# A change to a kernel

A Trainium2 kernel in raw Bass. Each change is traced through the code before it is run; then its result is given, and at the end why.

## The inputs

From the reference program:

~~~python
kernel_name = 'mk_adj_preln_d4_adj_512_fc15c1'
~~~

The reference program's inputs, by name, type and shape:

~~~text
x: float32 [64, 256, 512]
adj: float32 [64, 256, 256]
L0_gnn_W: float32 [512, 512]
L0_gnn_a: float32 [1024, 1]
L1_gnn_kernel: float32 [512, 512]
L1_gnn_bias: float32 [512]
L2_gnn_kernel: float32 [512, 512]
L3_gnn_W: float32 [512, 1024]
~~~

## The kernel

This version passes the check below. Parts that the changes do not touch are left out, as marked.

~~~python
from contextlib import ExitStack
import concourse.bass as bass
from concourse import mybir
F32 = mybir.dt.float32
F32R = mybir.dt.float32r
ALU = mybir.AluOpType
ACT = mybir.ActivationFunctionType
AX = mybir.AxisListType
P = 128
LAYERS = 4
STREAMS = 4
MASKED = -9000000000000000.0
SLOPE = 0.2
LN_EPS = 1e-5
DEG_EPS = 1e-6
class Schedule:
    def __init__(self, graphs):
        self.graphs = graphs
        self.turns = graphs // STREAMS
        self.rounds = LAYERS * self.turns + STREAMS - 1
        self.steps = STREAMS * self.rounds
        self.span = STREAMS * LAYERS
        self.first, self.last = -3, self.steps
        self.loop_at = self.span + STREAMS
        whole = next(k for k in range(self.span, self.steps) if not self.valid(k))
        self.loops = (whole - 3 - self.loop_at) // self.span
    def valid(self, k):
        s, r = k % STREAMS, k // STREAMS
        return 0 <= k < self.steps and 0 <= r - s < LAYERS * self.turns
    def layer(self, k):
        return (k // STREAMS - k % STREAMS) % LAYERS if self.valid(k) else None
    def graph(self, k):
        s, r = k % STREAMS, k // STREAMS
        return STREAMS * ((r - s) // LAYERS) + s
    def count(self, k, layers=range(LAYERS)):
        return sum(self.layer(i) in layers for i in range(k + 1) if self.valid(i))
class Step:
    def __init__(self, plan, k, turn):
        self.plan, self.k, self.turn = plan, k, turn
        self.valid, self.layer = plan.valid(k), plan.layer(k)
        self.stream = k % STREAMS
        self.odd = k % 2
        self.g0 = plan.graph(k) if self.valid else None
# ... lines 44 to 52 left out
    def graph(self, ahead=0):
        g = self.g0 + ahead
        return g if self.turn is None else g + STREAMS * self.turn
    def done(self, back=0, layers=range(LAYERS), per=1, part=None):
        def value_at(k):
            k -= back
            if part is None:
                return per * self.plan.count(k, layers)
            return per * self.plan.count(k - 1, layers) + (part + 1 if self.plan.layer(k) in layers else 0)
        return self.affine(value_at)
    def done_by_last(self, layer, per=1):
        def value_at(k):
            before = [i for i in range(k) if self.plan.layer(i) == layer]
            return per * self.plan.count(before[-1]) if before else 0
        return self.affine(value_at)
def gnn_kernel(nc, x, adj, adj_t, w_all, w0_t, a_cols, bias, out):
    G, N, F = x.shape
    NT = N // P
    FT = F // P
    HALF = FT // NT
    plan = Schedule(G)
    L0, L1, L2, L3 = (0,), (1,), (2,), (3,)
    NW = 5
    DOTS = 2 * NT
    with ExitStack() as ctx:
        def sb(name, shape, dt=F32):
            return ctx.enter_context(nc.sbuf_tensor(name, shape, dt))
        def sem(name):
            return ctx.enter_context(nc.semaphore(name))
        w_hi = sb("w_hi", [P, NW, FT, F], F32R)
        w_lo = sb("w_lo", [P, NW, FT, F], F32R)
        v_rows = sb("v_rows", [P, 2, F])
        bias_rows = sb("bias_rows", [P, F])
        ident = sb("ident", [P, P])
        minus_half, ones, ln_eps, minus_one = (sb(n, [P, NT]) for n in ("minus_half", "ones", "ln_eps", "minus_one"))
        carrier = sb("carrier", [P, 1])
        a_sb = sb("a_sb", [P, 2, FT])
        xs = sb("xs", [P, STREAMS, NT, F])
        a_raw = sb("a_raw", [P, STREAMS, NT, N])
        a_hi = sb("a_hi", [P, STREAMS, NT, N], F32R)
# ... lines 93 to 98 left out
        x_in = sb("x_in", [P, 2, NT, F])
        a_rows = sb("a_rows", [P, NT, N])
# ... lines 101 to 106 left out
        t_mean = sb("t_mean", [P, FT, N])
        ht_hi = sb("ht_hi", [P, FT, N], F32R)
        ht_lo = sb("ht_lo", [P, FT, N], F32R)
        recip_rows = sb("recip_rows", [P, N])
        act_out = sb("act_out", [P, 2, NT, F])
        scores = sb("scores", [P, NT, N])
        mask_add = sb("mask_add", [P, NT, N])
# ... lines 114 to 128 left out
        T = ctx.enter_context(nc.psum_tensor("T", [P, FT, N], F32))
        O = ctx.enter_context(nc.psum_tensor("O", [P, 2, NT, F], F32))
        X = ctx.enter_context(nc.psum_tensor("X", [P, 2, F], F32))
        wh_rows = X[:, 0, 0:N]
        recip_psum = X[:, 0, 0:N]
        stage = [xs[:, NT * b:NT * b + NT].rearrange("p s n f -> p (s n) f") for b in range(2)]
        stage_in = [sem(f"stage_in{b}") for b in range(2)]
        consts_in = sem("consts_in")
        x_loaded = [sem(f"x_loaded{b}") for b in range(2)]
        a_loaded = [sem(f"a_loaded{s}") for s in range(STREAMS)]
        rows_loaded = sem("rows_loaded")
        out_stored = [sem(f"out_stored{b}") for b in range(2)]
        w_hi_ready, w_lo_ready = sem("w_hi_ready"), sem("w_lo_ready")
        v_psum_ready, v_ready = sem("v_psum_ready"), sem("v_ready")
        ident_zero, ident_ready, columns_ready = sem("ident_zero"), sem("ident_ready"), sem("columns_ready")
        t_ready, o_ready = sem("t_ready"), sem("o_ready")
        wh_rows_ready, recip_psum_ready, ht_psum_ready = sem("wh_rows_ready"), sem("recip_psum_ready"), sem("ht_psum_ready")
# ... lines 146 to 153 left out
        wh_ready, mask_ready, scores_ready, masked_ready, neg_ready, exp_ready, s_rec_ready, p_hi_ready, p_lo_ready = (
            sem("wh_ready"), sem("mask_ready"), sem("scores_ready"), sem("masked_ready"), sem("neg_ready"),
            sem("exp_ready"), sem("s_rec_ready"), sem("p_hi_ready"), sem("p_lo_ready"))
        t_hi_ready, t_lo_ready, t_mean_ready, recip_rows_ready, ht_hi_ready, ht_lo_ready = (
            sem("t_hi_ready"), sem("t_lo_ready"), sem("t_mean_ready"), sem("recip_rows_ready"),
            sem("ht_hi_ready"), sem("ht_lo_ready"))
        exp_out_ready, elu_neg_ready, affine_ready, relu_ready, dve_finished, elu_ready = (
            sem("exp_out_ready"), sem("elu_neg_ready"), sem("affine_ready"), sem("relu_ready"),
            sem("dve_finished"), sem("elu_ready"))
        def periods(eng):
            for j in range(plan.first, plan.loop_at):
                yield lambda k, j=j: Step(plan, j + k, None)
            with eng.Fori(0, plan.loops) as turn:
                for j in range(plan.loop_at, plan.loop_at + plan.span):
                    yield lambda k, j=j: Step(plan, j + k, turn)
            for j in range(plan.loop_at + plan.span * plan.loops, plan.last + 2):
                yield lambda k, j=j: Step(plan, j + k, None)
        def wait(eng, semaphore, value):
            if isinstance(value, int) and value <= 0:
                return
            eng.wait_ge(semaphore, value)
        def tiles(dram, g):
            return dram[g].rearrange("(m p) f -> p m f", p=P)
        def graph_turn(step, every, ahead=0):
            return step.affine(lambda k: 16 * ((plan.graph(k) + ahead) // every + 1))
        def free_act_out(eng, k):
            wait(eng, elu_ready, k.done(2, layers=L0, per=NT))
            wait(eng, dve_finished, k.done(2, per=NT))
            wait(eng, out_stored[k.odd], k.affine(lambda i: 16 * sum(
                plan.layer(e) == 3 for e in range(i - 1) if e % 2 == i % 2)))
        block = ctx.enter_context(nc.Block())
        @block.sync
        def _(sp):
            w_tiles = [w_all[i].rearrange("(c p) n -> p c n", p=P) for i in range(NW)]
            order = [w0_t.rearrange("(c p) n -> p c n", p=P)] + w_tiles
            sp.dma_start(a_sb[:], a_cols).then_inc(consts_in, 16)
            sp.dma_start(bias_rows[:], bias.partition_broadcast(P)).then_inc(consts_in, 16)
            for n, source in enumerate(order):
                if n == 2:
                    sp.wait_ge(v_psum_ready, 1)
                    for g in range(2):
                        sp.dma_start(x_in[:, g], tiles(x, g)).then_inc(x_loaded[g], 16)
                        sp.dma_start(a_raw[:, g], tiles(adj_t, g)).then_inc(a_loaded[g], 16)
                    sp.dma_start(a_rows[:], tiles(adj, 0)).then_inc(rows_loaded, 16)
                elif n > 2:
                    sp.wait_ge(w_lo_ready, n - 2)
                sp.dma_start(stage[n % 2], source).then_inc(stage_in[n % 2], 16)
            for s in range(2, STREAMS):
                sp.dma_start(a_raw[:, s], tiles(adj_t, s)).then_inc(a_loaded[s], 16)
            for step in periods(sp):
                done = step(-1)
                if done.layer == 3:
                    sp.wait_ge(dve_finished, done.done(per=NT))
                    sp.dma_start(tiles(out, done.graph()), act_out[:, done.odd]).then_inc(out_stored[done.stream % 2], 16)
                if done.layer == 0 and done.g0 + 2 < G:
                    sp.wait_ge(dve_finished, done.done(per=NT))
                    sp.dma_start(x_in[:, done.stream % 2], tiles(x, done.graph(2))).then_inc(x_loaded[done.stream % 2], 16)
                att = step(2)
                if att.layer == 0 and att.g0 + 1 < G:
                    sp.wait_ge(deg_ready, att.done(layers=L0))
                    sp.dma_start(a_rows[:], tiles(adj, att.graph(1))).then_inc(rows_loaded, 16)
                pre = step(3)
                if pre.layer == 2 and pre.g0 + STREAMS < G:
                    sp.wait_ge(a_lo_ready, pre.done(layers=L2))
                    sp.dma_start(a_raw[:, pre.stream], tiles(adj_t, pre.graph(STREAMS))).then_inc(a_loaded[pre.stream], 16)
            for b in range(2):
                sp.wait_ge(out_stored[b], 16 * (G // 2))
        @block.tensor
        def _(pe):
            def product(psum, pairs):
                last = None
                for n, (s_hi, s_lo, m_hi, m_lo) in enumerate(pairs):
                    for i, (s, m) in enumerate(((s_hi, m_hi), (s_hi, m_lo), (s_lo, m_hi))):
                        last = nc.tensor.matmul(psum, s, m, start=(n == 0 and i == 0),
                                                stop=(n == len(pairs) - 1 and i == 2))
                return last
            pe.wait_ge(consts_in, 32)
            pe.wait_ge(stage_in[0], 16)
            for v in range(2):
                for c in range(FT):
                    last = nc.tensor.matmul(X[:, v], a_sb[:, v, c:c + 1].to_broadcast([P, P]), stage[0][:, c],
                                            start=(c == 0), stop=(c == FT - 1))
            last.then_inc(v_psum_ready, 1)
            pe.wait_ge(ident_ready, 1)
            pe.wait_ge(v_ready, 1)
            pe.wait_ge(w_hi_ready, NW)
            pe.wait_ge(w_lo_ready, NW)
            def transpose_h(k, half):
                for f in range(HALF * half, HALF * half + HALF):
                    for m in range(NT):
                        c = (f % HALF) * N + m * P
                        last = nc.tensor.transpose(X[:, 1 - half, c:c + P], h[:, k.odd, m, f * P:f * P + P], ident[:])
                last.then_inc(ht_psum_ready, 1)
            def gather(k):
                if k.layer == 3:
                    wait(pe, deg_recip_ready, k.done(layers=L0))
                    wait(pe, scores_ready, k.done(layers=L0, per=NT))
                    wait(pe, ht_lo_ready, k.done(1, layers=L3, per=2))
                    for m in range(NT):
                        last = nc.tensor.transpose(recip_psum[:, m * P:m * P + P],
                                                   deg_recip[:, k.stream, m:m + 1].to_broadcast([P, P]), ident[:])
                    last.then_inc(recip_psum_ready, 1)
                    wait(pe, h_ready, k.done(per=NT))
                    transpose_h(k, 0)
                wait(pe, h_hi_ready, k.done(per=NT))
                wait(pe, h_lo_ready, k.done(per=NT))
                if k.layer == 0:
                    wait(pe, p_lo_ready, k.done(layers=L0, per=NT))
                    m_hi, m_lo = p_hi, p_lo
                else:
                    m_hi, m_lo = a_hi[:, k.stream], a_lo[:, k.stream]
                if k.layer == 1:
                    wait(pe, ah_hi_ready, k.done(layers=L1, per=2))
                    wait(pe, ah_lo_ready, k.done(layers=L1, per=2))
                if k.layer == 2:
                    wait(pe, a_hi_ready, k.done(layers=L2))
                    wait(pe, a_lo_ready, k.done(layers=L2))
                for b in range(2):
                    wait(pe, t_lo_ready, k.done(1, per=2, part=b))
                    for f in range(HALF * b, HALF * b + HALF):
                        c = slice(f * P, f * P + P)
                        last = product(T[:, f], [(h_hi[:, k.odd, m, c], h_lo[:, k.odd, m, c], m_hi[:, m], m_lo[:, m])
                                                 for m in range(NT)])
                    last.then_inc(t_ready, 1)
                if k.layer == 3:
                    wait(pe, recip_rows_ready, k.done(layers=L3))
                    transpose_h(k, 1)
            def spread_scores(k):
                wait(pe, wh_ready, k.done(layers=L0, per=DOTS))
                wait(pe, scores_ready, k.done(1, layers=L0, per=NT))
                wait(pe, ht_lo_ready, k.done(1, layers=L3, per=2))
                for m in range(NT):
                    last = nc.tensor.transpose(wh_rows[:, m * P:m * P + P],
                                               wh[:, k.g0 % 2, 0, m:m + 1].to_broadcast([P, P]), ident[:])
                last.then_inc(wh_rows_ready, 1)
            def project(k):
                for n in range(NT):
                    c = slice(n * P, n * P + P)
                    wait(pe, dve_finished, k.done(2, per=NT, part=n))
                    pairs = []
                    if k.layer == 3:
                        if n == 0:
                            wait(pe, ht_hi_ready, k.done(layers=L3, per=2))
                            wait(pe, ht_lo_ready, k.done(layers=L3, per=2))
                        pairs += [(ht_hi[:, f, c], ht_lo[:, f, c], w_hi[:, 3, f], w_lo[:, 3, f]) for f in range(FT)]
                    if n == 0:
                        wait(pe, t_hi_ready, k.done(per=2))
                        wait(pe, t_lo_ready, k.done(per=2))
                    w = {0: 0, 1: 1, 2: 2, 3: 4}[k.layer]
                    pairs += [(t_hi[:, k.odd, f, c], t_lo[:, k.odd, f, c], w_hi[:, w, f], w_lo[:, w, f]) for f in range(FT)]
                    product(O[:, k.odd, n], pairs).then_inc(o_ready, 1)
            for step in periods(pe):
                if step(1).valid:
                    gather(step(1))
                if step(2).layer == 0:
                    spread_scores(step(2))
                if step(0).valid:
                    project(step(0))
        def flat_blocks(t):
            flat = t.rearrange("p m n -> p (m n)")
            diag = t.rearrange("p m (b c) -> p (m b) c", b=NT)[:, 0:NT * NT:NT + 1]
            return diag, flat[:, P:NT * N - P]
        @block.scalar
        def _(act):
            for n in range(NW):
                b = (n + 1) % 2
                act.wait_ge(stage_in[b], 16 * ((n + 1) // 2 + 1))
                nc.scalar.copy(w_hi[:, n], stage[b]).then_inc(w_hi_ready, 1)
            def finish(k):
                if k.layer == 0:
                    for n in range(NT):
                        wait(act, o_ready, k.done(per=NT, part=n))
                        if n == 0:
                            free_act_out(act, k)
                        nc.scalar.activation(act_out[:, k.odd, n], O[:, k.odd, n], ACT.Exp).then_inc(exp_out_ready, 1)
                    for n in range(NT):
                        wait(act, exp_out_ready, k.done(layers=L0, per=NT, part=n))
                        nc.scalar.activation(act_out[:, k.odd, n], act_out[:, k.odd, n], ACT.Relu, bias=1.0,
                                             scale=-1.0).then_inc(elu_neg_ready, 1)
                if k.layer == 2:
                    for n in range(NT):
                        wait(act, o_ready, k.done(per=NT, part=n))
                        if n == 0:
                            free_act_out(act, k)
                            wait(act, row_mask_ready, k.done(layers=L2))
                        nc.scalar.activation(act_out[:, k.odd, n], O[:, k.odd, n], ACT.Relu,
                                             scale=row_mask[:, k.stream, n:n + 1]).then_inc(relu_ready, 1)
            def gather(k):
                wait(act, o_ready, k.done(2, per=NT))
                if k.layer == 3:
                    wait(act, recip_psum_ready, k.done(layers=L3))
                    wait(act, t_mean_ready, k.done(1, layers=L3, per=2))
                    nc.scalar.copy(recip_rows[:], recip_psum).then_inc(recip_rows_ready, 1)
                    for b in range(2):
                        wait(act, t_mean_ready, k.done(layers=L3, per=2, part=b))
                        c = slice(HALF * b, HALF * b + HALF)
                        nc.scalar.copy(t_hi[:, k.odd, c], t_mean[:, c]).then_inc(t_hi_ready, 1)
                    wait(act, o_ready, k.done_by_last(3, per=NT))
                    for half in range(2):
                        wait(act, ht_psum_ready, k.done(layers=L3, per=2, part=half))
                        nc.scalar.copy(ht_hi[:, HALF * half:HALF * half + HALF],
                                       X[:, 1 - half].rearrange("p (f n) -> p f n", f=HALF)).then_inc(ht_hi_ready, 1)
                    return
                for b in range(2):
                    wait(act, t_ready, k.done(per=2, part=b))
                    c = slice(HALF * b, HALF * b + HALF)
                    nc.scalar.copy(t_hi[:, k.odd, c], T[:, c]).then_inc(t_hi_ready, 1)
# ... lines 361 to 365 left out
            def prepare(k):
                if k.layer == 1:
                    diag, rest = flat_blocks(a_hi[:, k.stream])
                    raw_diag, raw_rest = flat_blocks(a_raw[:, k.stream])
                    wait(act, t_ready, k.done(8, per=2))
                    wait(act, a_loaded[k.stream], graph_turn(k, STREAMS))
                    nc.scalar.copy(rest, raw_rest).then_inc(ah_hi_ready, 1)
                    wait(act, diag_ready, k.done(layers=L1))
                    nc.scalar.copy(diag, a_diag[:]).then_inc(ah_hi_ready, 1)
                if k.layer == 2:
                    diag, _ = flat_blocks(a_hi[:, k.stream])
                    raw_diag, _ = flat_blocks(a_raw[:, k.stream])
                    wait(act, t_ready, k.done(4, per=2))
                    nc.scalar.copy(diag, raw_diag).then_inc(a_hi_ready, 1)
                wait(act, ln_ready, k.done())
                wait(act, h_lo_ready, k.done(2, per=NT))
                wait(act, wh_ready, k.done(2, layers=L0, per=DOTS))
                wait(act, ht_psum_ready, k.done(2, layers=L3, per=2))
                wait(act, t_ready, k.done(2, per=2))
                source = x_in[:, k.g0 % 2] if k.layer == 0 else xs[:, k.stream]
                for m in range(NT):
                    scale, shift = ln_scale[:, k.odd, m:m + 1], ln_bias[:, k.odd, m:m + 1]
                    total = h_sum[:, k.stream, m:m + 1] if k.layer == 2 else None
                    nc.scalar.activation(h[:, k.odd, m], source[:, m], ACT.Relu, bias=shift, scale=scale,
                                         accum_out=total).then_inc(h_ready, 1)
                    nc.scalar.activation(h_hi[:, k.odd, m], source[:, m], ACT.Relu, bias=shift,
                                         scale=scale).then_inc(h_hi_ready, 1)
            for step in periods(act):
                if step(-1).valid:
                    finish(step(-1))
                if step(1).valid:
                    gather(step(1))
                if step(2).layer == 0:
                    exps(step(2))
                if step(3).valid:
                    prepare(step(3))
        @block.vector
        def _(dve):
            for n in range(NW):
                b = (n + 1) % 2
                dve.wait_ge(w_hi_ready, n + 1)
                nc.vector.tensor_tensor(w_lo[:, n], stage[b], w_hi[:, n].bitcast(F32), ALU.subtract).then_inc(w_lo_ready, 1)
                if n == 0:
                    dve.wait_ge(v_psum_ready, 1)
                    nc.vector.tensor_copy(v_rows[:], X[:]).then_inc(v_ready, 1)
            def add_mask(k):
                wait(dve, wh_ready, k.done(layers=L0, per=DOTS))
                wait(dve, a_loaded[k.stream], graph_turn(k, STREAMS))
                nc.vector.tensor_scalar(mask_add[:], a_raw[:, k.stream], 0.5, MASKED, ALU.is_le,
                                        ALU.mult).then_inc(mask_ready, 1)
            def finish(k):
                if k.layer in (1, 3):
                    free_act_out(dve, k)
                for n in range(NT):
                    here, psum, state = act_out[:, k.odd, n], O[:, k.odd, n], xs[:, k.stream, n]
                    if k.layer != 2:
                        wait(dve, o_ready, k.done(per=NT, part=n))
                    if k.layer == 0:
                        wait(dve, exp_out_ready, k.done(layers=L0, per=NT, part=n))
                        nc.vector.scalar_tensor_tensor(state, psum, 0.0, x_in[:, k.g0 % 2, n], ALU.max,
                                                       ALU.add).then_inc(dve_finished, 1)
                    if k.layer == 1:
                        nc.vector.scalar_tensor_tensor(here, psum, deg_rsqrt[:, k.stream, n:n + 1], bias_rows[:],
                                                       ALU.mult, ALU.add).then_inc(affine_ready, 1)
                    if k.layer == 2:
                        wait(dve, relu_ready, k.done(layers=L2, per=NT, part=n))
                        nc.vector.tensor_tensor(state, here, state, ALU.add).then_inc(dve_finished, 1)
                    if k.layer == 3:
                        nc.vector.scalar_tensor_tensor(here, psum, 0.0, state, ALU.max, ALU.add).then_inc(dve_finished, 1)
                if k.layer == 1:
                    for n in range(NT):
                        wait(dve, affine_ready, k.done(layers=L1, per=NT, part=n))
                        nc.vector.scalar_tensor_tensor(xs[:, k.stream, n], act_out[:, k.odd, n], 0.0,
                                                       xs[:, k.stream, n], ALU.max, ALU.add).then_inc(dve_finished, 1)
# ... lines 440 to 450 left out
            def softmax_parts(k):
# ... lines 452 to 455 left out
                for m in range(NT):
                    nc.vector.tensor_scalar(p_hi[:, m], scores[:, m], s_rec[:, m:m + 1], None,
                                            ALU.mult).then_inc(p_hi_ready, 1)
                for m in range(NT):
                    wait(dve, p_hi_ready, k.done(layers=L0, per=NT, part=m))
                    nc.vector.scalar_tensor_tensor(p_lo[:, m], scores[:, m], s_rec[:, m:m + 1],
                                                   p_hi[:, m].bitcast(F32), ALU.mult, ALU.subtract).then_inc(p_lo_ready, 1)
            def gather(k):
                if k.layer == 3:
                    wait(dve, recip_rows_ready, k.done(layers=L3))
                    wait(dve, t_hi_ready, k.done(1, per=2))
                    for b in range(2):
                        c = slice(HALF * b, HALF * b + HALF)
                        wait(dve, t_ready, k.done(per=2, part=b))
                        nc.vector.tensor_tensor(t_mean[:, c], T[:, c], recip_rows[:].unsqueeze(1).to_broadcast([P, HALF, N]),
                                                ALU.mult).then_inc(t_mean_ready, 1)
                for b in range(2):
                    c = slice(HALF * b, HALF * b + HALF)
                    whole = t_mean if k.layer == 3 else T
                    wait(dve, t_hi_ready, k.done(per=2, part=b))
                    nc.vector.tensor_tensor(t_lo[:, k.odd, c], whole[:, c], t_hi[:, k.odd, c].bitcast(F32),
                                            ALU.subtract).then_inc(t_lo_ready, 1)
                if k.layer == 3:
                    for half in range(2):
                        transposed(k, half)
            def transposed(k, half):
                c = slice(HALF * half, HALF * half + HALF)
                wait(dve, ht_hi_ready, k.done(layers=L3, per=2, part=half))
                nc.vector.tensor_tensor(ht_lo[:, c], X[:, 1 - half].rearrange("p (f n) -> p f n", f=HALF),
                                        ht_hi[:, c].bitcast(F32), ALU.subtract).then_inc(ht_lo_ready, 1)
            def degrees(k):
                wait(dve, rows_loaded, k.affine(lambda i: 16 * (plan.graph(i) + 1)))
                nc.vector.tensor_reduce(deg[:, k.stream], a_rows[:], AX.X, ALU.add).then_inc(deg_ready, 1)
                wait(dve, deg_ready, k.done(layers=L0))
                nc.vector.tensor_scalar(deg_floor[:, k.stream], deg[:, k.stream], DEG_EPS, None,
                                        ALU.max).then_inc(deg_floor_ready, 1)
                wait(dve, deg_floor_ready, k.done(layers=L0))
                nc.vector.reciprocal(deg_recip[:, k.stream], deg_floor[:, k.stream]).then_inc(deg_recip_ready, 1)
            def statistics(k):
                if k.layer == 0:
                    source = x_in[:, k.g0 % 2]
                    wait(dve, x_loaded[k.g0 % 2], graph_turn(k, 2))
                else:
                    source = xs[:, k.stream]
                    if k.layer == 1:
                        wait(dve, elu_ready, k.done(4, layers=L0, per=NT))
                    else:
                        wait(dve, dve_finished, k.done(4, per=NT))
                wait(dve, ln_ready, k.done(2))
                for m in range(NT):
                    nc.vector.bn_stats(ln_stats[:, k.odd, m], source[:, m]).then_inc(stats_ready, 1)
                wait(dve, stats_ready, k.done(per=NT))
                nc.vector.memset(carrier[:], 0.0)
                for m in range(NT):
                    nc.vector.bn_aggr(ln_mv[:, k.odd, m], ln_stats[:, k.odd, m]).then_inc(mv_ready, 1)
            def prepare(k):
# ... lines 512 to 531 left out
                if k.layer == 0:
                    for m in range(NT):
                        wait(dve, h_ready, k.done(per=NT, part=m))
                        for v in range(2):
                            n = 2 * m + v
                            wait(dve, wh_ready, k.done(layers=L0, per=DOTS, part=n - 2) if n >= 2
                                 else k.done(1, layers=L0, per=DOTS))
                            nc.vector.tensor_tensor_reduce(
                                out=(scores, mask_add)[v][:].rearrange("p m n -> p (m n)"), in0=h[:, k.odd, m],
                                in1=v_rows[:, v], scale=1.0, scalar=0.0, op0=ALU.mult, op1=ALU.add,
                                accum_out=wh[:, k.g0 % 2, v, m:m + 1]).then_inc(wh_ready, 1)
            for step in periods(dve):
                if step(2).layer == 0:
                    add_mask(step(2))
                if step(-1).valid:
                    finish(step(-1))
# ... lines 548 to 551 left out
                if step(2).layer == 0:
                    softmax_parts(step(2))
                    degrees(step(2))
                if step(3).valid:
                    statistics(step(3))
                    prepare(step(3))
        @block.gpsimd
        def _(pool):
            nc.gpsimd.memset(ident[:], 0.0).then_inc(ident_zero, 1)
            for tile, value in ((minus_half, -0.5), (ones, 1.0), (ln_eps, LN_EPS), (minus_one, -1.0)):
                nc.gpsimd.memset(tile[:], value).then_inc(columns_ready, 1)
            pool.wait_ge(ident_zero, 1)
            nc.gpsimd.affine_select(out=ident[:], in_=ident[:], compare_op=ALU.not_equal, fill=1.0, base=0,
                                    pattern=[[-1, P]], channel_multiplier=1).then_inc(ident_ready, 1)
            pool.wait_ge(columns_ready, 4)
            def finish(k):
                if k.layer == 0:
                    for n in range(NT):
                        wait(pool, dve_finished, k.done(per=NT, part=n))
                        wait(pool, elu_neg_ready, k.done(layers=L0, per=NT, part=n))
                        nc.gpsimd.tensor_tensor(xs[:, k.stream, n], xs[:, k.stream, n], act_out[:, k.odd, n],
                                                ALU.subtract).then_inc(elu_ready, 1)
            def degrees(k):
                wait(pool, deg_ready, k.done(layers=L0))
                nc.gpsimd.tensor_tensor(deg_one[:, k.stream], deg[:, k.stream], ones[:], ALU.add).then_inc(deg_one_ready, 1)
                wait(pool, deg_one_ready, k.done(layers=L0))
                nc.gpsimd.tensor_tensor(deg_rsqrt[:, k.stream], deg_one[:, k.stream], minus_half[:],
                                        ALU.pow).then_inc(deg_rsqrt_ready, 1)
            def prepare(k):
                b = k.odd
                wait(pool, h_ready, k.done(2, per=NT))
                wait(pool, h_hi_ready, k.done(2, per=NT))
                wait(pool, mv_ready, k.done(per=NT))
                nc.gpsimd.tensor_tensor(ln_var[:, b], ln_mv[:, b, :, 1], ln_eps[:], ALU.add).then_inc(ln_part, 1)
                wait(pool, ln_part, k.done(per=3, part=0))
                scale = ln_rstd[:, b] if k.layer == 1 else ln_scale[:, b]
                nc.gpsimd.tensor_tensor(scale, ln_var[:, b], minus_half[:], ALU.pow).then_inc(ln_part, 1)
                wait(pool, ln_part, k.done(per=3, part=1))
                if k.layer == 1:
                    wait(pool, deg_rsqrt_ready, k.done(layers=L0))
                    nc.gpsimd.tensor_tensor(ln_scale[:, b], ln_rstd[:, b], deg_rsqrt[:, k.stream],
                                            ALU.mult).then_inc(ln_scaled, 1)
                    wait(pool, ln_scaled, k.done(layers=L1))
                nc.gpsimd.tensor_tensor(ln_ms[:, b], ln_mv[:, b, :, 0], ln_scale[:, b], ALU.mult).then_inc(ln_part, 1)
                wait(pool, ln_part, k.done(per=3, part=2))
                nc.gpsimd.tensor_tensor(ln_bias[:, b], ln_ms[:, b], minus_one[:], ALU.mult).then_inc(ln_ready, 1)
                for m in range(NT):
                    wait(pool, h_ready, k.done(per=NT, part=m))
                    wait(pool, h_hi_ready, k.done(per=NT, part=m))
                    wait(pool, t_ready, k.done(2, per=2))
                    nc.gpsimd.tensor_tensor(h_lo[:, b, m], h[:, b, m], h_hi[:, b, m].bitcast(F32),
                                            ALU.subtract).then_inc(h_lo_ready, 1)
            for step in periods(pool):
                if step(-1).valid:
                    finish(step(-1))
                if step(2).layer == 0:
                    degrees(step(2))
                if step(3).valid:
                    prepare(step(3))
def kernel(x, adj, L0_gnn_W, L0_gnn_a, L1_gnn_kernel, L1_gnn_bias, L2_gnn_kernel, L3_gnn_W):
    import numpy as np
    import concourse.bacc as bacc
    from concourse.bass_utils import run_bass_kernel_spmd
    x, adj = np.asarray(x), np.asarray(adj)
    w3_t = np.asarray(L3_gnn_W).T
    f = x.shape[-1]
    arrays = {
        "x": np.ascontiguousarray(x),
        "adj": np.ascontiguousarray(adj),
        "adj_t": np.ascontiguousarray(adj.transpose(0, 2, 1)),
        "w_all": np.ascontiguousarray(np.stack([np.asarray(L0_gnn_W), np.asarray(L1_gnn_kernel),
                                                np.asarray(L2_gnn_kernel), w3_t[:f], w3_t[f:]])),
        "w0_t": np.ascontiguousarray(np.asarray(L0_gnn_W).T),
        "a_cols": np.ascontiguousarray(np.asarray(L0_gnn_a).reshape(2, f // 128, 128).transpose(2, 0, 1)),
        "bias": np.ascontiguousarray(np.asarray(L1_gnn_bias)),
    }
    nc = bacc.Bacc("TRN2", target_bir_lowering=False, num_devices=1)
    aps = {n: nc.dram_tensor(n, a.shape, F32, kind="ExternalInput").ap() for n, a in arrays.items()}
    out = nc.dram_tensor("out", x.shape, F32, kind="ExternalOutput").ap()
    gnn_kernel(nc, out=out, **aps)
# ... lines 632 to 634 left out
~~~

## The check

Each version is built for the chip and then run in the instruction-level simulator with its race detector on. The run must end, and the outputs must be finite and agree with the reference within bounds. A version can fail by a data race, a semaphore race, a deadlock, NaN or inf, wrong values, a read of memory that it has not written, or a refusal by the build. The simulator fills memory that was never written with NaN and refuses most reads of bytes that still belong to an earlier tile.

## Change 1, to the kernel above

~~~diff
--- before.py
+++ after.py
@@ -13,6 +13,7 @@
 SLOPE = 0.2
 LN_EPS = 1e-5
 DEG_EPS = 1e-6
+WEIGHTS = 5
 class Schedule:
     def __init__(self, graphs):
         self.graphs = graphs
@@ -65,28 +66,33 @@
             before = [i for i in range(k) if self.plan.layer(i) == layer]
             return per * self.plan.count(before[-1]) if before else 0
         return self.affine(value_at)
-def gnn_kernel(nc, x, adj, adj_t, w_all, w0_t, a_cols, bias, out):
+class Period:
+    def __init__(self, plan, j, turn):
+        self.plan, self.j, self.turn = plan, j, turn
+        self.half = j + 3 if 0 <= j + 3 < 2 * WEIGHTS else None
+    def __call__(self, n):
+        return Step(self.plan, self.j + n, self.turn)
+def gnn_kernel(nc, x, adj, adj_t, w_all, a_vecs, bias, out):
     G, N, F = x.shape
     NT = N // P
     FT = F // P
     HALF = FT // NT
     plan = Schedule(G)
-    L0, L1, L2, L3 = (0,), (1,), (2,), (3,)
-    NW = 5
+    L0, L1, L2, L3, L012 = (0,), (1,), (2,), (3,), (0, 1, 2)
     DOTS = 2 * NT
     with ExitStack() as ctx:
         def sb(name, shape, dt=F32):
             return ctx.enter_context(nc.sbuf_tensor(name, shape, dt))
         def sem(name):
             return ctx.enter_context(nc.semaphore(name))
-        w_hi = sb("w_hi", [P, NW, FT, F], F32R)
-        w_lo = sb("w_lo", [P, NW, FT, F], F32R)
+        w_hi = sb("w_hi", [P, WEIGHTS, FT, F], F32R)
+        w_lo = sb("w_lo", [P, WEIGHTS, FT, F], F32R)
         v_rows = sb("v_rows", [P, 2, F])
         bias_rows = sb("bias_rows", [P, F])
         ident = sb("ident", [P, P])
         minus_half, ones, ln_eps, minus_one = (sb(n, [P, NT]) for n in ("minus_half", "ones", "ln_eps", "minus_one"))
         carrier = sb("carrier", [P, 1])
-        a_sb = sb("a_sb", [P, 2, FT])
+        v_cols = sb("v_cols", [P, 2, FT])
         xs = sb("xs", [P, STREAMS, NT, F])
         a_raw = sb("a_raw", [P, STREAMS, NT, N])
         a_hi = sb("a_hi", [P, STREAMS, NT, N], F32R)
@@ -131,15 +137,17 @@
         X = ctx.enter_context(nc.psum_tensor("X", [P, 2, F], F32))
         wh_rows = X[:, 0, 0:N]
         recip_psum = X[:, 0, 0:N]
-        stage = [xs[:, NT * b:NT * b + NT].rearrange("p s n f -> p (s n) f") for b in range(2)]
-        stage_in = [sem(f"stage_in{b}") for b in range(2)]
-        consts_in = sem("consts_in")
+        stage = [xs[:, 2], xs[:, 3], t_mean[:].rearrange("p (c f) n -> p c (f n)", c=HALF)]
+        def half_weight(i):
+            return i // 2, slice(HALF * (i % 2), HALF * (i % 2) + HALF)
+        stage_in = [sem(f"stage_in{b}") for b in range(len(stage))]
+        vectors_in, bias_in = sem("vectors_in"), sem("bias_in")
         x_loaded = [sem(f"x_loaded{b}") for b in range(2)]
         a_loaded = [sem(f"a_loaded{s}") for s in range(STREAMS)]
         rows_loaded = sem("rows_loaded")
         out_stored = [sem(f"out_stored{b}") for b in range(2)]
         w_hi_ready, w_lo_ready = sem("w_hi_ready"), sem("w_lo_ready")
-        v_psum_ready, v_ready = sem("v_psum_ready"), sem("v_ready")
+        v_cols_ready, v_psum_ready, v_ready = sem("v_cols_ready"), sem("v_psum_ready"), sem("v_ready")
         ident_zero, ident_ready, columns_ready = sem("ident_zero"), sem("ident_ready"), sem("columns_ready")
         t_ready, o_ready = sem("t_ready"), sem("o_ready")
         wh_rows_ready, recip_psum_ready, ht_psum_ready = sem("wh_rows_ready"), sem("recip_psum_ready"), sem("ht_psum_ready")
@@ -154,20 +162,20 @@
         wh_ready, mask_ready, scores_ready, masked_ready, neg_ready, exp_ready, s_rec_ready, p_hi_ready, p_lo_ready = (
             sem("wh_ready"), sem("mask_ready"), sem("scores_ready"), sem("masked_ready"), sem("neg_ready"),
             sem("exp_ready"), sem("s_rec_ready"), sem("p_hi_ready"), sem("p_lo_ready"))
-        t_hi_ready, t_lo_ready, t_mean_ready, recip_rows_ready, ht_hi_ready, ht_lo_ready = (
-            sem("t_hi_ready"), sem("t_lo_ready"), sem("t_mean_ready"), sem("recip_rows_ready"),
+        t_hi_ready, t_lo_ready, mean_lo_ready, t_mean_ready, recip_rows_ready, ht_hi_ready, ht_lo_ready = (
+            sem("t_hi_ready"), sem("t_lo_ready"), sem("mean_lo_ready"), sem("t_mean_ready"), sem("recip_rows_ready"),
             sem("ht_hi_ready"), sem("ht_lo_ready"))
         exp_out_ready, elu_neg_ready, affine_ready, relu_ready, dve_finished, elu_ready = (
             sem("exp_out_ready"), sem("elu_neg_ready"), sem("affine_ready"), sem("relu_ready"),
             sem("dve_finished"), sem("elu_ready"))
         def periods(eng):
             for j in range(plan.first, plan.loop_at):
-                yield lambda k, j=j: Step(plan, j + k, None)
+                yield Period(plan, j, None)
             with eng.Fori(0, plan.loops) as turn:
                 for j in range(plan.loop_at, plan.loop_at + plan.span):
-                    yield lambda k, j=j: Step(plan, j + k, turn)
+                    yield Period(plan, j, turn)
             for j in range(plan.loop_at + plan.span * plan.loops, plan.last + 2):
-                yield lambda k, j=j: Step(plan, j + k, None)
+                yield Period(plan, j, None)
         def wait(eng, semaphore, value):
             if isinstance(value, int) and value <= 0:
                 return
@@ -184,23 +192,27 @@
         block = ctx.enter_context(nc.Block())
         @block.sync
         def _(sp):
-            w_tiles = [w_all[i].rearrange("(c p) n -> p c n", p=P) for i in range(NW)]
-            order = [w0_t.rearrange("(c p) n -> p c n", p=P)] + w_tiles
-            sp.dma_start(a_sb[:], a_cols).then_inc(consts_in, 16)
-            sp.dma_start(bias_rows[:], bias.partition_broadcast(P)).then_inc(consts_in, 16)
-            for n, source in enumerate(order):
-                if n == 2:
-                    sp.wait_ge(v_psum_ready, 1)
-                    for g in range(2):
-                        sp.dma_start(x_in[:, g], tiles(x, g)).then_inc(x_loaded[g], 16)
-                        sp.dma_start(a_raw[:, g], tiles(adj_t, g)).then_inc(a_loaded[g], 16)
-                    sp.dma_start(a_rows[:], tiles(adj, 0)).then_inc(rows_loaded, 16)
-                elif n > 2:
-                    sp.wait_ge(w_lo_ready, n - 2)
-                sp.dma_start(stage[n % 2], source).then_inc(stage_in[n % 2], 16)
+            def load_half(i):
+                w, c = half_weight(i)
+                b = i % len(stage)
+                if i >= len(stage):
+                    sp.wait_ge(w_lo_ready, i - len(stage) + 1)
+                sp.dma_start(stage[b], w_all[w].rearrange("(c p) n -> p c n", p=P)[:, c]).then_inc(stage_in[b], 16)
+            sp.dma_start(v_rows[:].rearrange("p v n -> p (v n)"),
+                         a_vecs.rearrange("v n -> (v n)").partition_broadcast(P)).then_inc(vectors_in, 16)
+            load_half(0)
+            load_half(1)
+            for g in range(2):
+                sp.dma_start(x_in[:, g], tiles(x, g)).then_inc(x_loaded[g], 16)
+                sp.dma_start(a_raw[:, g], tiles(adj_t, g)).then_inc(a_loaded[g], 16)
+            sp.dma_start(a_rows[:], tiles(adj, 0)).then_inc(rows_loaded, 16)
+            sp.dma_start(bias_rows[:], bias.partition_broadcast(P)).then_inc(bias_in, 16)
+            load_half(2)
             for s in range(2, STREAMS):
                 sp.dma_start(a_raw[:, s], tiles(adj_t, s)).then_inc(a_loaded[s], 16)
             for step in periods(sp):
+                if step.half is not None and step.half > 2:
+                    load_half(step.half)
                 done = step(-1)
                 if done.layer == 3:
                     sp.wait_ge(dve_finished, done.done(per=NT))
@@ -227,17 +239,13 @@
                         last = nc.tensor.matmul(psum, s, m, start=(n == 0 and i == 0),
                                                 stop=(n == len(pairs) - 1 and i == 2))
                 return last
-            pe.wait_ge(consts_in, 32)
-            pe.wait_ge(stage_in[0], 16)
+            pe.wait_ge(ident_ready, 1)
+            pe.wait_ge(v_cols_ready, 2 * FT)
             for v in range(2):
                 for c in range(FT):
-                    last = nc.tensor.matmul(X[:, v], a_sb[:, v, c:c + 1].to_broadcast([P, P]), stage[0][:, c],
-                                            start=(c == 0), stop=(c == FT - 1))
+                    last = nc.tensor.transpose(X[:, v, c * P:c * P + P], v_cols[:, v, c:c + 1].to_broadcast([P, P]), ident[:])
             last.then_inc(v_psum_ready, 1)
-            pe.wait_ge(ident_ready, 1)
             pe.wait_ge(v_ready, 1)
-            pe.wait_ge(w_hi_ready, NW)
-            pe.wait_ge(w_lo_ready, NW)
             def transpose_h(k, half):
                 for f in range(HALF * half, HALF * half + HALF):
                     for m in range(NT):
@@ -269,15 +277,13 @@
                     wait(pe, a_hi_ready, k.done(layers=L2))
                     wait(pe, a_lo_ready, k.done(layers=L2))
                 for b in range(2):
-                    wait(pe, t_lo_ready, k.done(1, per=2, part=b))
+                    wait(pe, t_lo_ready, k.done(1, layers=L012, per=2, part=b))
+                    wait(pe, t_mean_ready, k.done(1, layers=L3, per=2, part=b))
                     for f in range(HALF * b, HALF * b + HALF):
                         c = slice(f * P, f * P + P)
                         last = product(T[:, f], [(h_hi[:, k.odd, m, c], h_lo[:, k.odd, m, c], m_hi[:, m], m_lo[:, m])
                                                  for m in range(NT)])
                     last.then_inc(t_ready, 1)
-                if k.layer == 3:
-                    wait(pe, recip_rows_ready, k.done(layers=L3))
-                    transpose_h(k, 1)
             def spread_scores(k):
                 wait(pe, wh_ready, k.done(layers=L0, per=DOTS))
                 wait(pe, scores_ready, k.done(1, layers=L0, per=NT))
@@ -286,8 +292,14 @@
                     last = nc.tensor.transpose(wh_rows[:, m * P:m * P + P],
                                                wh[:, k.g0 % 2, 0, m:m + 1].to_broadcast([P, P]), ident[:])
                 last.then_inc(wh_rows_ready, 1)
-            def project(k):
+            def project(k, following):
+                w = {0: 0, 1: 1, 2: 2, 3: 4}[k.layer]
+                if k.turn is None:
+                    wait(pe, w_lo_ready, 2 * w + 2)
                 for n in range(NT):
+                    if n == 1 and following.layer == 3:
+                        wait(pe, recip_rows_ready, following.done(layers=L3))
+                        transpose_h(following, 1)
                     c = slice(n * P, n * P + P)
                     wait(pe, dve_finished, k.done(2, per=NT, part=n))
                     pairs = []
@@ -298,8 +310,8 @@
                         pairs += [(ht_hi[:, f, c], ht_lo[:, f, c], w_hi[:, 3, f], w_lo[:, 3, f]) for f in range(FT)]
                     if n == 0:
                         wait(pe, t_hi_ready, k.done(per=2))
-                        wait(pe, t_lo_ready, k.done(per=2))
-                    w = {0: 0, 1: 1, 2: 2, 3: 4}[k.layer]
+                        wait(pe, *((mean_lo_ready, k.done(layers=L3, per=2)) if k.layer == 3 else
+                                   (t_lo_ready, k.done(layers=L012, per=2))))
                     pairs += [(t_hi[:, k.odd, f, c], t_lo[:, k.odd, f, c], w_hi[:, w, f], w_lo[:, w, f]) for f in range(FT)]
                     product(O[:, k.odd, n], pairs).then_inc(o_ready, 1)
             for step in periods(pe):
@@ -308,17 +320,25 @@
                 if step(2).layer == 0:
                     spread_scores(step(2))
                 if step(0).valid:
-                    project(step(0))
+                    project(step(0), step(1))
+                elif step(1).layer == 3:
+                    wait(pe, recip_rows_ready, step(1).done(layers=L3))
+                    transpose_h(step(1), 1)
         def flat_blocks(t):
             flat = t.rearrange("p m n -> p (m n)")
             diag = t.rearrange("p m (b c) -> p (m b) c", b=NT)[:, 0:NT * NT:NT + 1]
             return diag, flat[:, P:NT * N - P]
         @block.scalar
         def _(act):
-            for n in range(NW):
-                b = (n + 1) % 2
-                act.wait_ge(stage_in[b], 16 * ((n + 1) // 2 + 1))
-                nc.scalar.copy(w_hi[:, n], stage[b]).then_inc(w_hi_ready, 1)
+            def split_weight(i):
+                w, c = half_weight(i)
+                b = i % len(stage)
+                act.wait_ge(stage_in[b], 16 * (i // len(stage) + 1))
+                nc.scalar.copy(w_hi[:, w, c], stage[b]).then_inc(w_hi_ready, 1)
+            def spread_recip(k):
+                wait(act, recip_psum_ready, k.done(layers=L3))
+                wait(act, mean_lo_ready, k.done(1, layers=L3, per=2))
+                nc.scalar.copy(recip_rows[:], recip_psum).then_inc(recip_rows_ready, 1)
             def finish(k):
                 if k.layer == 0:
                     for n in range(NT):
@@ -341,9 +361,6 @@
             def gather(k):
                 wait(act, o_ready, k.done(2, per=NT))
                 if k.layer == 3:
-                    wait(act, recip_psum_ready, k.done(layers=L3))
-                    wait(act, t_mean_ready, k.done(1, layers=L3, per=2))
-                    nc.scalar.copy(recip_rows[:], recip_psum).then_inc(recip_rows_ready, 1)
                     for b in range(2):
                         wait(act, t_mean_ready, k.done(layers=L3, per=2, part=b))
                         c = slice(HALF * b, HALF * b + HALF)
@@ -391,23 +408,41 @@
                     nc.scalar.activation(h_hi[:, k.odd, m], source[:, m], ACT.Relu, bias=shift,
                                          scale=scale).then_inc(h_hi_ready, 1)
             for step in periods(act):
+                if step(1).layer == 3:
+                    spread_recip(step(1))
                 if step(-1).valid:
                     finish(step(-1))
+                if step(3).layer == 0:
+                    prepare(step(3))
                 if step(1).valid:
                     gather(step(1))
                 if step(2).layer == 0:
                     exps(step(2))
-                if step(3).valid:
+                if step(3).layer in (1, 2, 3):
                     prepare(step(3))
+                if step.half is not None:
+                    split_weight(step.half)
         @block.vector
         def _(dve):
-            for n in range(NW):
-                b = (n + 1) % 2
-                dve.wait_ge(w_hi_ready, n + 1)
-                nc.vector.tensor_tensor(w_lo[:, n], stage[b], w_hi[:, n].bitcast(F32), ALU.subtract).then_inc(w_lo_ready, 1)
-                if n == 0:
-                    dve.wait_ge(v_psum_ready, 1)
-                    nc.vector.tensor_copy(v_rows[:], X[:]).then_inc(v_ready, 1)
+            def split_weight(i):
+                w, c = half_weight(i)
+                dve.wait_ge(w_hi_ready, i + 1)
+                nc.vector.tensor_tensor(w_lo[:, w, c], stage[i % len(stage)], w_hi[:, w, c].bitcast(F32),
+                                        ALU.subtract).then_inc(w_lo_ready, 1)
+            def weight_vectors():
+                dve.wait_ge(vectors_in, 16)
+                for c in range(FT):
+                    dve.wait_ge(stage_in[c // HALF], 16)
+                    for v in range(2):
+                        if c:
+                            dve.wait_ge(v_cols_ready, 2 * c + v - 1)
+                        nc.vector.tensor_tensor_reduce(
+                            out=(scores, mask_add)[v][:].rearrange("p m n -> p (m n)"), in0=stage[c // HALF][:, c % HALF],
+                            in1=v_rows[:, v], scale=1.0, scalar=0.0, op0=ALU.mult, op1=ALU.add,
+                            accum_out=v_cols[:, v, c:c + 1]).then_inc(v_cols_ready, 1)
+                dve.wait_ge(v_psum_ready, 1)
+                nc.vector.tensor_copy(v_rows[:], X[:]).then_inc(v_ready, 1)
+            weight_vectors()
             def add_mask(k):
                 wait(dve, wh_ready, k.done(layers=L0, per=DOTS))
                 wait(dve, a_loaded[k.stream], graph_turn(k, STREAMS))
@@ -416,6 +451,8 @@
             def finish(k):
                 if k.layer in (1, 3):
                     free_act_out(dve, k)
+                if k.layer == 1 and k.turn is None:
+                    dve.wait_ge(bias_in, 16)
                 for n in range(NT):
                     here, psum, state = act_out[:, k.odd, n], O[:, k.odd, n], xs[:, k.stream, n]
                     if k.layer != 2:
@@ -463,7 +500,7 @@
             def gather(k):
                 if k.layer == 3:
                     wait(dve, recip_rows_ready, k.done(layers=L3))
-                    wait(dve, t_hi_ready, k.done(1, per=2))
+                    wait(dve, mean_lo_ready, k.done(1, layers=L3, per=2))
                     for b in range(2):
                         c = slice(HALF * b, HALF * b + HALF)
                         wait(dve, t_ready, k.done(per=2, part=b))
@@ -474,7 +511,7 @@
                     whole = t_mean if k.layer == 3 else T
                     wait(dve, t_hi_ready, k.done(per=2, part=b))
                     nc.vector.tensor_tensor(t_lo[:, k.odd, c], whole[:, c], t_hi[:, k.odd, c].bitcast(F32),
-                                            ALU.subtract).then_inc(t_lo_ready, 1)
+                                            ALU.subtract).then_inc(mean_lo_ready if k.layer == 3 else t_lo_ready, 1)
                 if k.layer == 3:
                     for half in range(2):
                         transposed(k, half)
@@ -541,6 +578,8 @@
                                 in1=v_rows[:, v], scale=1.0, scalar=0.0, op0=ALU.mult, op1=ALU.add,
                                 accum_out=wh[:, k.g0 % 2, v, m:m + 1]).then_inc(wh_ready, 1)
             for step in periods(dve):
+                if step(3).layer == 0:
+                    statistics(step(3))
                 if step(2).layer == 0:
                     add_mask(step(2))
                 if step(-1).valid:
@@ -552,9 +591,12 @@
                 if step(2).layer == 0:
                     softmax_parts(step(2))
                     degrees(step(2))
+                if step(3).layer in (1, 2, 3):
+                    statistics(step(3))
                 if step(3).valid:
-                    statistics(step(3))
                     prepare(step(3))
+                if step.half is not None:
+                    split_weight(step.half)
         @block.gpsimd
         def _(pool):
             nc.gpsimd.memset(ident[:], 0.0).then_inc(ident_zero, 1)
@@ -604,10 +646,10 @@
             for step in periods(pool):
                 if step(-1).valid:
                     finish(step(-1))
+                if step(3).valid:
+                    prepare(step(3))
                 if step(2).layer == 0:
                     degrees(step(2))
-                if step(3).valid:
-                    prepare(step(3))
 def kernel(x, adj, L0_gnn_W, L0_gnn_a, L1_gnn_kernel, L1_gnn_bias, L2_gnn_kernel, L3_gnn_W):
     import numpy as np
     import concourse.bacc as bacc
@@ -621,8 +663,7 @@
         "adj_t": np.ascontiguousarray(adj.transpose(0, 2, 1)),
         "w_all": np.ascontiguousarray(np.stack([np.asarray(L0_gnn_W), np.asarray(L1_gnn_kernel),
                                                 np.asarray(L2_gnn_kernel), w3_t[:f], w3_t[f:]])),
-        "w0_t": np.ascontiguousarray(np.asarray(L0_gnn_W).T),
-        "a_cols": np.ascontiguousarray(np.asarray(L0_gnn_a).reshape(2, f // 128, 128).transpose(2, 0, 1)),
+        "a_vecs": np.ascontiguousarray(np.asarray(L0_gnn_a).reshape(2, f)),
         "bias": np.ascontiguousarray(np.asarray(L1_gnn_bias)),
     }
     nc = bacc.Bacc("TRN2", target_bir_lowering=False, num_devices=1)
~~~

### Trace

1. The hunks in order, with N=256 and F=512 taken from the shapes (NT=2, FT=4, HALF=2).
- `WEIGHTS`, `Period`, `L012`: `half = j + 3` for j=-3..6.
- `a_sb` becomes `v_cols`, the same size; `stage` becomes `xs[:,2]`, `xs[:,3]` and a view of `t_mean`.
- Semaphores: a third `stage_in`, plus `vectors_in`, `bias_in`, `v_cols_ready`, `mean_lo_ready`.
- SP: half-weight loads, seven of them inside periods.
- PE: start-up transposes into X; T guarded by `t_lo_ready` over L012 and `t_mean_ready` over L3; `transpose_h(.,1)` moved into `project`; a per-layer weight wait.
- ACT: `spread_recip` first, L0 `prepare` before `gather`, splits last.
- DVE: `weight_vectors`, early L0 `statistics`, splits last, a bias wait, a `mean_lo_ready` increment.
- Pool: `prepare` before `degrees`. Host: `a_vecs`.

2. Shapes. `xs[:,2]` is [P,2,512]. `t_mean` [P,4,256] viewed "p (c f) n -> p c (f n)" with c=2 is also [P,2,512]. A half weight is `[:, c]` with two 128-row blocks of 512, so all three match. SBUF does not grow, and PSUM stays at T 2 banks, O 4 and X 2. Four more semaphores in total, on the printed list, remain below the 256 on the core, of which some are reserved.

3. Start-up values. Old X held sum_n a[n]·W[j,n]. Now `in0=stage[c // HALF][:, c % HALF]` holds rows c·128+p of W, reduced against a, giving `v_cols[p,v,c]`. The transpose of a broadcast column puts v[c·128+j] in column j of every partition. The value is the same. `v_rows` is filled by DMA (`vectors_in` 16), read by the reductions, and overwritten only after `v_psum_ready`, which follows `v_cols_ready` 8. The junk outputs into `scores` and `mask_add` wait for the previous one: `2 * c + v - 1` is 1 for c=1,v=0 and 2 for c=1,v=1. PE waits for `ident_ready` before its transposes.

4. Stage reuse. Halves 0,3,6,9 use `xs[:,2]`; 1,4,7 use `xs[:,3]`; 2,5,8 use `t_mean`. `load_half(3)` waits for `w_lo_ready` 1, which follows ACT's copy through `w_hi_ready`, and the DVE reductions before it. Half 9 waits for 7. ACT's target is `16 * (i // 3 + 1)`: 16, 32, 48, 64 on buffer 0, with only one load of a buffer in flight. No partial counts mix, which is the hazard the Trainium skill's DMA page warns of.

5. Do real users of these buffers arrive too early? Valid steps: 0(L0), 4(L1), 5(L0), 8(L2), 9(L1), 10(L0), 12(L3), 13(L2), 14(L1), 15(L0), 16(L0). Half 9 is split at j=6. Stream 2 of `xs` is first written by finish(10) at j=11, stream 3 by finish(15) at j=16. `t_mean` is first written by gather(12) at j=11, while half 8 is split at j=5. DVE is the writer in each case and waited for ACT's copies. VectorE is strict FIFO, and DVE has passed semaphore waits such as `stats_ready` since its own reads. No clash.

6. Are weights ready? project(0) waits for 2 (splits at j=-3,-2); project(4) waits for 4 (split 3 at j=0); project(8) waits for 6 (j=2); project(12) waits for 10 (j=6). Inside the loop, from j=20, the wait is skipped, but every weight was awaited before. SP's load of half i in period i-3 needs split i-3 from period i-6, so SP, ACT and DVE form no cycle.

7. Split counters. `t_lo_ready` now rises only for L012 and `mean_lo_ready` for L3. PE's T guard for step k uses the previous step: for L012, t_lo part b, which follows ACT's T read; for L3, only `t_mean` reads T, so `t_mean_ready` part b frees that bank. Each half is one 2 KiB bank. `project` selects the matching counter. `t_mean` reuse waits for earlier `mean_lo_ready`, which covers ACT's t_hi read too; so does `recip_rows` reuse.

8. Can `spread_scores(step(2))` overwrite recip data in X[:,0] before the moved `transpose_h(step(1), 1)`? That needs step k L0 with k-1 L3. For s≥1, layer(k-1)=layer(k)+1=1; for s=0, layer(k-1)=layer(k)=0. It never happens. Half 1 still waits for `recip_rows_ready`. For k=12, step(0)=11 is invalid, and the `elif` branch issues the transpose.

9. Consecutive L3 steps, 27 and 28. At j=27 PE does gather(28), the n=0 product, half 1 of step 28, then the n=1 product. ACT's `done_by_last(3)` waits for project(27) whole before writing `ht_hi`. PE's half 1 needs only `recip_rows_ready`, which `spread_recip` gives at the start of the ACT period. Reuse of X is guarded by `ht_lo_ready` through step 27 at gather(28). No cycle; the transpose and the products use different banks, X and O.

10. Early ACT `prepare` for L0 at k=j+3. It waits for `t_ready` through j+1, from PE gather, which needs t_lo or t_mean of step j and p_lo or a_* of earlier periods, not ACT gather(j+1). It waits for `ht_psum_ready` through j+1; could that step be L3? For L0, k-2 is L2 (s≥2) or L1 (s=0,1), so that wait concerns older steps. `ln_ready` comes from Pool prepare, which needs early DVE `statistics` and Pool finish; ACT finish is already issued.

11. Early L0 `statistics` needs x. Graph 4 (k=16) is read at j=13; its load follows finish(10) at j=11, target `16 * 3`. Graph 5 (k=21) is read at j=18; its load follows finish(15) at j=16. Both come earlier. At j=13 `exps(15)` follows prepare(16), whose `wh_ready` target counts L0 only through 14, so no wait points forward.

12. Pool `prepare` before `degrees`: L1 waits for `deg_rsqrt_ready` of all L0 ≤ k. If k-1 were L0, its degrees would now lie behind the wait. For L1, k-1 is L2 (s≥1) or L1 (s=0): k=20 has k-1=19, L1, and step 16's degrees were done at j=14. The suspicion is answered by `layer`.

13. Bias: DVE waits for `bias_in` 16 at the first L1 finish, j=5, before any read. Parts of `affine`, `exps`, `mask_scores`, `prepare` and `softmax_parts` are left out; an unseen wait on `t_lo_ready` cannot be checked.

14. No printed line yields a fault. The riskiest new access is half 1 of `transpose_h` into X[:,0] after `spread_scores`; `wait(pe, recip_rows_ready, following.done(layers=L3))` together with the layer pattern closes it. The forecast is a pass.

Verdict before the run: it passes the check (chance of passing: 85 in 100).

### Result

The version passed the check.

## Why change 1 passed

A near version failed with a semaphore race:

~~~text
SemaphoreRace: DVE (I-5131) waits for semaphore $103 consts_in >= 16, which can be met by SP (I-52) (incremented it to 16) and also by SP (I-60) (incremented it to 32): on hardware the wait may pass after either.
~~~

From that version to this one:

~~~diff
--- before.py
+++ after.py
@@ -142,5 +142,5 @@
             return i // 2, slice(HALF * (i % 2), HALF * (i % 2) + HALF)
         stage_in = [sem(f"stage_in{b}") for b in range(len(stage))]
-        consts_in = sem("consts_in")
+        vectors_in, bias_in = sem("vectors_in"), sem("bias_in")
         x_loaded = [sem(f"x_loaded{b}") for b in range(2)]
         a_loaded = [sem(f"a_loaded{s}") for s in range(STREAMS)]
@@ -200,5 +200,5 @@
                 sp.dma_start(stage[b], w_all[w].rearrange("(c p) n -> p c n", p=P)[:, c]).then_inc(stage_in[b], 16)
             sp.dma_start(v_rows[:].rearrange("p v n -> p (v n)"),
-                         a_vecs.rearrange("v n -> (v n)").partition_broadcast(P)).then_inc(consts_in, 16)
+                         a_vecs.rearrange("v n -> (v n)").partition_broadcast(P)).then_inc(vectors_in, 16)
             load_half(0)
             load_half(1)
@@ -207,5 +207,5 @@
                 sp.dma_start(a_raw[:, g], tiles(adj_t, g)).then_inc(a_loaded[g], 16)
             sp.dma_start(a_rows[:], tiles(adj, 0)).then_inc(rows_loaded, 16)
-            sp.dma_start(bias_rows[:], bias.partition_broadcast(P)).then_inc(consts_in, 16)
+            sp.dma_start(bias_rows[:], bias.partition_broadcast(P)).then_inc(bias_in, 16)
             load_half(2)
             for s in range(2, STREAMS):
@@ -431,5 +431,5 @@
                                         ALU.subtract).then_inc(w_lo_ready, 1)
             def weight_vectors():
-                dve.wait_ge(consts_in, 16)
+                dve.wait_ge(vectors_in, 16)
                 for c in range(FT):
                     dve.wait_ge(stage_in[c // HALF], 16)
@@ -453,5 +453,5 @@
                     free_act_out(dve, k)
                 if k.layer == 1 and k.turn is None:
-                    dve.wait_ge(consts_in, 32)
+                    dve.wait_ge(bias_in, 16)
                 for n in range(NT):
                     here, psum, state = act_out[:, k.odd, n], O[:, k.odd, n], xs[:, k.stream, n]
@@ -647,8 +647,8 @@
                 if step(-1).valid:
                     finish(step(-1))
+                if step(3).valid:
+                    prepare(step(3))
                 if step(2).layer == 0:
                     degrees(step(2))
-                if step(3).valid:
-                    prepare(step(3))
 def kernel(x, adj, L0_gnn_W, L0_gnn_a, L1_gnn_kernel, L1_gnn_bias, L2_gnn_kernel, L3_gnn_W):
     import numpy as np
~~~

The start-up wait on the attention vectors could most easily have broken. SP issues the DMA into `v_rows`, then several others, then the one into `bias_rows`, with no wait on the first. Of these two, DVE needs only `v_rows` before its reductions; the weight halves have their own wait on `stage_in`.

In this version each DMA has its own semaphore. `vectors_in` and `bias_in` each have one increment of 16, so `dve.wait_ge(vectors_in, 16)` and `dve.wait_ge(bias_in, 16)` can each be met by one transfer only.

The near version put both increments on `consts_in` and waited for 16, later for 32. Its message names the wait `consts_in >= 16`, which SP (I-52) or SP (I-60) can meet. I-52 and I-60 are likely the vector and bias loads. The old kernel also shared `consts_in`, but its only wait was `pe.wait_ge(consts_in, 32)`, the full sum, which needs both.

The deciding rule is in the message: different increments must not be able to meet one wait. The DMA page of the Trainium skill gives the chip's reason: up to 16 engines finish independently, so a later DMA's early increments can fill the count while the first has not fully landed. On a chip the near version's wait on `consts_in` could then pass while `v_rows` is only partly loaded (not run).

The trace in hindsight. The forecast was right. Steps 3 and 13 come closest to deciding it: they put the `v_rows` read behind `vectors_in` 16 and the bias read behind `bias_in` 16. Neither says that each semaphore has a single incrementing DMA, the point the near version fails on; step 4 makes that test only for `stage_in`.



Step 10 is thin. It says `ln_ready` comes from Pool prepare but does not test Pool's `degrees` against the early ACT `prepare` at j=13, where steps 15 and 16 are both L0; `prepare` standing first on Pool keeps that free of a cycle. Step 13 leaves open the unprinted waits, possibly on `t_lo_ready`; the result settles that doubt for the simulator only.

To carry over. When a change makes a consumer wait for only the first of several DMAs that used to be awaited together, check that the partial wait's semaphore has no other DMA in flight incrementing it. A shared semaphore is sound there only when the wait is for the full sum, or when each increment that the wait does not count is ordered after the wait or after the increments that it counts.
